# A change to a kernel

A Trainium2 kernel in raw Bass. Each change is traced through the code before it is run; then its result is given, and at the end why.

## The inputs

From the reference program:

~~~python
kernel_name = 'mk_xattn_ffn_d1_seqx_r4_17b2b6'
~~~

The reference program's inputs, by name, type and shape:

~~~text
x: float32 [1, 2048, 256]
ctx_1024: float32 [1, 1601, 256]
L0_xattn_w1: float32 [256, 1024]
L0_xattn_b1: float32 [1024]
L0_xattn_w2: float32 [1024, 256]
L0_xattn_b2: float32 [256]
L0_xattn_g1: float32 [256]
L0_xattn_beta1: float32 [256]
L0_xattn_g2: float32 [256]
L0_xattn_beta2: float32 [256]
L0_xattn_g3: float32 [256]
L0_xattn_beta3: float32 [256]
L0_ffn_wg: float32 [8, 256]
L0_ffn_w1: float32 [8, 512, 256]
L0_ffn_w3: float32 [8, 512, 256]
L0_ffn_w2: float32 [8, 256, 512]
~~~

## The kernel

This version passes the check below. Parts that the changes do not touch are left out, as marked.

~~~python
import numpy as np
import concourse.bass as bass
from concourse import mybir
from contextlib import ExitStack
F32, F16, U32, I32 = mybir.dt.float32, mybir.dt.float16, mybir.dt.uint32, mybir.dt.int32
ALU = mybir.AluOpType
ACT = mybir.ActivationFunctionType
X = mybir.AxisListType.X
P = 128
S, D = 2048, 256
L = 1601
DFF = 1024
NE, NI = 8, 512
TOP = 2
NT = S // P
KD = D // P
NZ = -(-L // P)
ZR = L - (NZ - 1) * P
KF = DFF // P
KI = NI // P
CH = 4 * P
TB = 4
NB = NT // TB
def full_tiles(blocks):
    return -(-(blocks * TB * TOP * P - NE * (P - 1)) // P)
PHASES = ((NB - 2, 0, full_tiles(NB - 2)),
          (NB - 1, full_tiles(NB - 2), full_tiles(NB - 1)),
          (NB, full_tiles(NB - 1), (TOP * S + NE * (P - 1)) // P))
EPS = 1e-5
WS = 64.0
SM = float(D) ** -0.5
MASKED = -60000.0
GS = 1024.0
SELF_SHIFT = -6.0
NP = KD * 2 + KI * D // CH
NJ = (TOP * S + NE * (P - 1)) // P
BL = NT
# ... lines 38 to 44 stand in the diff
def xattn_ffn_moe(nc, x, z, zT, w1, w2, wgT, we, b1, rows, out):
    with ExitStack() as ctx:
        def sb(name, shape, dt=F32):
            return ctx.enter_context(nc.sbuf_tensor(name, shape, dt))
        def sem(name):
            return ctx.enter_context(nc.semaphore(name))
        hrow = nc.dram_tensor("hrow", (S + SPARE * P, 2 * D), F16, kind="Internal").ap()
        ident = sb("ident", [P, P])
        ident16 = sb("ident16", [P, P], F16)
        mask = sb("mask", [P, P], F16)
        tri = sb("tri", [P, P], F16)
        ones = sb("ones", [P, P], F16)
        expo = sb("expo", [P, TB])
        bridge = sb("bridge", [P, 3])
        gap = sb("gap", [P, NJ])
        iota8 = sb("iota8", [P, NE])
        ebase = sb("ebase", [P, NE])
        cuts = sb("cuts", [P, NT])
        cutf = sb("cutf", [P, NT])
        tri8 = sb("tri8", [P, NE, NE])
        jot = sb("jot", [P, NJ])
# ... lines 66 to 72 left out
        arena = sb("arena", [P, NE * NP * 2 * CH], F16)
        ew = arena[:].rearrange("p (n a c) -> p n a c", a=2, c=CH)
        NA = NE * NP * 2 * CH
# ... lines 76 to 81 left out
        FREE0 = -(-NT * (DV + D) // (2 * CH))
        FREE1 = z0 // (2 * CH)
# ... lines 84 to 96 left out
        def row_cols(q, a, c):
            at, w = c * 2 * CH + a * (CH if c < 3 else P), CW[c]
            return prow[:, q, at:at + w]
        def prob_t(q, a, m, r):
            c, k = m // 4, m % 4
            at = q * 2 * NT * P + c * 2 * CH + a * (CH if c < 3 else P) + k * P
            return ph[:r, at:at + P]
        def ybT(u, a, k):
            if u == NB - 1 and a:
                return ph[:, 4096 + k * CH:4096 + (k + 1) * CH]
            return prow[:, k, ROW:ROW + CH] if a else ph[:, k * 2 * NT * P + ROW:k * 2 * NT * P + ROW + CH]
# ... lines 108 to 153 left out
        def q_row(t):
            return stage[:, t % 2, CH:PW].bitcast(F16)[:, :2 * D]
        def inside(buf, at, shape, dt=F32):
            n = int(np.prod(shape[1:]))
            v = buf[:].rearrange("p a b -> p (a b)")[:, at:at + n].bitcast(dt)
# ... lines 159 to 161 left out
        def route(j, at, shape, dt=F32):
            if j == 0:
                return inside(u, at, shape, dt)
            n = int(np.prod(shape[1:]))
            names = " ".join("abc"[:len(shape) - 1])
            return turned[:, at:at + n].bitcast(dt).rearrange(
# ... lines 168 to 178 left out
        def q_home(q, at, shape):
            v = stage[:, q, CH + at:CH + at + int(np.prod(shape[1:]))]
# ... lines 181 to 190 left out
        before = inside(qst, 7 * NJ, [P, NJ], U32)
# ... lines 192 to 206 left out
        def hot_rows(j):
            at = j * TB * TOP * P if j < NB - 1 else 5120
            return ph[:, at:at + TB * TOP * P].rearrange("p (k r) -> p k r", r=P)
# ... lines 210 to 218 left out
        ps = [ctx.enter_context(nc.psum_tensor(f"ps{n}", [P, CH], F32)) for n in range(8)]
        C_CH = -(-L // CH)
        CW = [CH] * (C_CH - 1) + [L - CH * (C_CH - 1)]
        psT = ps[4:6]
        psO = ps[6:8]
        psQ = ps[2:4]
        acc = ps[4:8]
        p16 = probT[:, 1].rearrange("p a t c -> p (a t c)").rearrange("p (s a c) -> p s a c", s=4, a=2)
        names = """vec_in b1_in x_pair x_in0 x_in1 x_in2 x_in3 consts fill_made z_in0 z_in1 z_in2 z_in3 stage_in0 stage_in1 st_hi st_lo
# ... lines 228 to 233 left out
            m_stat m_agg m_var m_rstd m_h m_hhi m_hlo h_t h_tr h_cp h_half r_logit r_lg r_rk r_used r_dl r_exp r_val r_cho r_rank r_run
            h_out x1_out fill_out r_count r_tab r_next r_made r_listed r_list chain links_p
            e_x0 e_x1 e_x2 e_x3 e_a0 e_a1 e_a2 e_a3 e_xtr e_xcp e_up e_sil e_act e_ahi e_alo e_down e_y
# ... lines 237 to 254 left out
        for k in range(KD):
            for a in range(0, DFF, CH):
                pieces.append((w1[k * P:(k + 1) * P, a:a + CH], wide(CH), w1s[:, 0, k, a:a + CH],
                               w1s[:, 1, k, a:a + CH], WS))
# ... lines 259 to 262 left out
        def expert_piece(n):
            return (we[n, :, :] if isinstance(n, int) else we[bass.ds(n, 1), :, :].rearrange("a p c -> p (a c)"),
                    wide(CH), ew[:, n, 0, :], ew[:, n, 1, :], WS)
# ... lines 266 to 273 left out
        def wait(eng, name, n):
            eng.wait_ge(sm[name], n)
# ... lines 276 to 299 left out
        def step_from(i):
            return sum(STEP_PIECES[:i]) + sum(len(CHUNK_PIECES[u]) for t, u in FIRST.items() if t < i)
# ... lines 302 to 306 left out
        def split_chunk(fn, eng, u, f):
            for n, at in enumerate(CHUNK_PIECES[u]):
                if at == f:
                    split_cross(fn, eng, chunk_from(u) + n)
        G_FF = N_SELF + len(cross)
        in_zT = -(-(z0 + 2 * NZ * D) // (2 * CH))
# ... lines 313 to 321 left out
        def rest_place(m):
            n = PLACE_OF[m % PLACES]
            if n < 4:
                return prob[:, 0, n * CH:(n + 1) * CH], f"z_in{n}", 16 * (N_SELF // SLOTS + m // PLACES + 1)
            if n < 6:
                q = (G_FF + n) % 2
                return stage[:, q, :CH], f"stage_in{q}", 16 * ((G_FF - N_SELF + 1 - q) // 2 + 1)
            return prob[:, 1, (n - 6) * CH:(n - 5) * CH], f"x_in{n - 6}", 32
# ... lines 330 to 367 left out
        NG = len(GROUPS)
        LAG = 2
        LAST_OF = [max(n for n, (j, _) in enumerate(GROUPS) if j == b) for b in range(NB)]
        def width_of(parts):
            return sum((TB - t0) * P for _, t0, _ in parts)
        L0_TRANS = {2: 1, 5: 2, 12: 3}
        L0_STATS = {2: 2, 9: 3}
        L0_NORM = {3: 2, 10: 3}
        L0_LOS = {2: 1, 5: 2, 12: 3}
        L0_VLO = {2: 1, 6: 2, 13: 3}
        S_ROWS = {LAST_OF[j] + LAG: j for j in range(NB - 1)}
        S_NORM = {LAST_OF[j] + LAG + 2: j for j in range(NB - 1)}
        FILL_AT = 8
        Q_AT = LAST_OF[2] + 3
        C_EARLY_AT = NG - 3
        SELF_PIECES = {7: 1}
        SELF_PIECES.update({s: 1 + s % 2 for s in range(14, 22)})
        SELF_PIECES.update({s: 2 - s % 2 for s in range(25, 33)})
        SELF_PIECES.update({s: 1 for s in range(33, NG)})
        assert sum(SELF_PIECES.values()) == N_SELF
# ... lines 388 to 395 stand in the diff
            return ps[2 - 2 * k] if u == NB - 1 else psT[k]
        def pv_sum(i):
            return ps[3][:, D:2 * D] if i == NT - 1 else psO[i % 2][:, :D]
        def q_cols(t):
# ... lines 400 to 421 stand in the diff
        def x_bank(n):
            if n < 2:
                return ps[2 - 2 * n][:, D:].bitcast(F16)
            return psT[n % 2][:, D:].bitcast(F16)
        block = ctx.enter_context(nc.Block())
        def store_x1(sp, j, tiles):
            wait(sp, "n_x1", j + 1)
            for n in tiles:
                sp.dma_start(out[n * P:(n + 1) * P, :], y[:, n, :]).then_inc(sm["x1_out"], 16)
        def h_turn(sp, j):
            wait(sp, "m_hlo", j + 1)
            for n in range(2):
                sp.dma_start_transpose(hT[:, 2 * n:2 * n + 2].rearrange("p m a k c -> p (m a k) c"),
                                       hs[:, 2 * n:2 * n + 2].rearrange("p m a d -> p (m a d)")
                                       ).then_inc(sm["h_t"], 16)
        def store_h(sp, j):
            wait(sp, "m_hlo", j + 1)
            sp.dma_start(hrow[j * TB * P:(j + 1) * TB * P, :].rearrange("(m p) c -> p m c", p=P),
                         hs.rearrange("p m a d -> p m (a d)")).then_inc(sm["h_out"], 16)
        @block.sync
        def _(sp):
# ... lines 443 to 487 left out
            for i in range(NT - 1):
# ... lines 489 to 509 left out
                for j, at in enumerate(FIRST_OUT):
                    if i in (at, at + 1):
                        store_x1(sp, j, range(j * TB + 2 * (i - at), j * TB + 2 * (i - at) + 2))
            def act_turn(n):
# ... lines 514 to 516 left out
                wait(sp, "e_alo", n + 1)
# ... lines 518 to 524 left out
            for n in range(NJ):
# ... lines 526 to 529 left out
                if n == H_AT:
# ... lines 531 to 534 left out
        def _(pool):
# ... lines 536 to 633 left out
            def rstd_of(pre, j):
                wait(pool, pre + "var", j + 1)
                g.tensor_tensor(rstd4[:], veps4[:], expo[:], ALU.pow).then_inc(sm[pre + "rstd"], 1)
            def out_scaled(j):
                rstd_of("n_", j)
# ... lines 639 to 673 left out
            def h_norm(j):
                rstd_of("m_", j)
# ... lines 676 to 708 left out
            rstd_of("n_", 2)
# ... lines 710 to 713 left out
            def gather(n):
# ... lines 715 to 719 left out
                wait(pool, "r_list", p + 1)
# ... lines 721 to 739 left out
                    if n % RING != 1:
                        pool.wait_ge(sm[f"e_add{(n - 2) % RING}"], done)
                    g.tensor_tensor(gap[:, n:n + 1], expo[:, 0:1], expo[:, 0:1], ALU.mult)
                wait(pool, "e_y", n + 1)
                g.indirect_dma_start(out[:rows_of(p), :], bass.IndirectOffsetOnAxis(ridx[:, n:n + 1], 0),
                                     ys[:, n % RING, :], None, compute_op=ALU.add
                                     ).then_inc(sm[f"e_add{n % RING}"], 16)
            gather(0)
            gather(1)
            out_adds(2)
            rstd_of("m_", 2)
            gather(2)
            gather(3)
            gather(4)
            rstd_of("n_", NB - 1)
            gather(5)
            gates(2)
            weigh(2)
            issued = 6
            for n in range(NJ):
                for _ in range(MOST):
# ... lines 761 to 770 stand in the diff
            add(NJ - 1)
        @block.scalar
        def _(act_):
            a = nc.scalar
            def copy(o, i):
                return a.activation(o, i, ACT.Copy)
            def l0_his(b):
                for k in range(KD):
                    wait(act_, "l0_tr", KD * b + k + 1)
                    copy(yT[:, 0, k, b * TB:(b + 1) * TB, :],
                         ps[2 + k][:].rearrange("p (m t) -> p m t", m=TB)).then_inc(sm["l0_hi"], 1)
                copy(yvh[:, b * TB:(b + 1) * TB, :D], y[:, b * TB:(b + 1) * TB, :]).then_inc(sm["l0_vhi"], 1)
            def c_exps(t, c):
                q, w = t % 2, CW[c]
                act_.wait_ge(sm["c_bias"], t + 1)
                a.activation(row_cols(q, 0, c), ps[c][:, :w], ACT.Exp, bias=nbias[:, q, :], scale=SM)
                a.activation(ps[c][:, :w], ps[c][:, :w], ACT.Exp, bias=nbias[:, q, :], scale=SM,
                             accum_out=esum[:, q, c:c + 1]).then_inc(sm["c_exp"], 1)
            def q_hi(t):
                if t > 2:
# ... lines 791 to 797 left out
            def s_exps(s):
                w = width_of(GROUPS[s][1])
                wait(act_, "s_scores", s + 1)
                a.activation(p16[:, s % 4, 0, :w], ps[s % 2][:, :w], ACT.Exp, bias=shift[:], scale=SM).then_inc(sm["s_exp"], 1)
                a.activation(ps[s % 2][:, :w], ps[s % 2][:, :w], ACT.Exp, bias=shift[:], scale=SM).then_inc(sm["s_exp"], 1)
# ... lines 803 to 844 left out
            def h_hi(j):
                wait(act_, "m_h", TB * (j + 1))
                if j:
                    wait(act_, "h_out", 16 * j)
                copy(hs[:, :, 0, :], h4).then_inc(sm["m_hhi"], 1)
            def h_copy(j, n):
                wait(act_, "h_tr", 2 * (j - 2) + n + 1)
                copy(hT[:, 2 * n:2 * n + 2].rearrange("p m a k c -> p (m a k c)"),
                     h_bank(j, n)[:].bitcast(F16)).then_inc(sm["h_cp"], 1)
# ... lines 854 to 859 left out
            def ffn(u):
                for f in range(KF):
# ... lines 862 to 866 left out
                    if u == 1 and f == 2:
                        h_hi(0)
                    if u == NB - 1 and f == 6:
                        out_scaled(2)
                    if u > 1:
                        for m in REST_AT[u].get(f, ()):
# ... lines 873 to 884 left out
            h_hi(1)
# ... lines 886 to 894 left out
            def silu(n, q):
                act_.wait_ge(sm["e_up"], n + 1)
                a.activation(sil[:, q, :], ps[2 * q][:], ACT.Silu, scale=1.0 / WS).then_inc(sm["e_sil"], 1)
            def act_hi(n, s):
# ... lines 899 to 901 left out
                copy(arow[:, s, 0, :], ps[2 * (s % 2) + 1][:]).then_inc(sm["e_ahi"], 1)
            def e_step(n, s, nxt=True):
                silu(n, s % 2)
                if nxt:
                    x_copy(n + 1, 1 - s % 2)
                act_hi(n, s)
            def weighted(n, s):
                act_.wait_ge(sm["e_down"], n + 1)
                wait(act_, "r_list", [p for p in range(3) if n >= PHASES[p][1]][-1] + 1)
                if n < RING:
                    wait(act_, "x1_out", 16 * TB * (NB - 2))
                else:
                    act_.wait_ge(sm[f"e_add{s}"], 4 * (n - s))
                a.activation(ys[:, s, :], psO[s % 2][:, :D], ACT.Copy, scale=rgate[:, n:n + 1]).then_inc(sm["e_y"], 1)
            x_copy(0, 0)
            x_copy(1, 1)
            a.activation(shift[:], shift[:], ACT.Silu)
            silu(0, 0)
            h_hi(2)
            x_copy(2, 0)
            act_hi(0, 0)
            silu(1, 1)
            h_copy(2, 0)
            act_hi(1, 1)
            x_copy(3, 1)
            h_copy(2, 1)
            for n in range(2, E_LOOP):
# ... lines 929 to 941 stand in the diff
            copy(actT[:, (NJ - 1) % RING, 0].rearrange("p k c -> p (k c)"),
                 last_bank(0)).then_inc(sm["e_lcp"], 1)
        @block.tensor
        def _(pe):
            t = nc.tensor
            def mm3(o, lhs, rhs, first, last):
                for n, (a, b) in enumerate(PARTS):
                    r = t.matmul(o, lhs(a), rhs(b), start=first and n == 0, stop=last and n == 2)
                return r
            def l0_trans(b):
                if b:
                    wait(pe, "l0_lo", KD * b)
                for m in range(TB):
                    wait(pe, "l0_nrm", TB * b + m + 1)
                    for k in range(KD):
                        r = t.transpose(ps[2 + k][:, m * P:(m + 1) * P], y[:, b * TB + m, k * P:(k + 1) * P], ident[:])
                        if m == TB - 1:
                            r.then_inc(sm["l0_tr"], 1)
            def q_trans(t):
                wait(pe, "s_y", t // TB + 1)
# ... lines 962 to 968 left out
            def c_scores(t_, cs, first=False):
# ... lines 970 to 974 left out
                for c in cs:
# ... lines 976 to 988 left out
                    for k in range(KD):
                        r = mm3(ps[c][:, :w], lambda a: qT[:, q, a, k, :],
                                lambda b: zTs[:, b, k, c * CH:c * CH + w], k == 0, k == KD - 1)
# ... lines 992 to 995 left out
            def first_scores():
                for n, (k, a, b) in enumerate(((0, 0, 0), (1, 0, 0), (0, 0, 1), (0, 1, 0), (1, 0, 1), (1, 1, 0))):
# ... lines 998 to 1001 left out
                    t.matmul(ps[0][:], yT[:, a, k, 0, :], yT[:, b, k, 0:TB, :], start=n == 0, stop=False)
                t.matmul(ps[0][:, :P], ident16[:], mask[:], start=False, stop=True).then_inc(sm["s_scores"], 1)
            def s_scores(s):
# ... lines 1005 to 1008 left out
                for n, (kt, t0, at) in enumerate(parts):
                    o = ps[s % 2][:, at:at + (TB - t0) * P]
# ... lines 1011 to 1014 left out
                    if diag:
                        r = t.matmul(ps[s % 2][:, at:at + P], ident16[:], mask[:], start=False, stop=True)
                r.then_inc(sm["s_scores"], 1)
            def s_pv(s):
                j, parts = GROUPS[s]
                wait(pe, "s_lo", s + 1)
                for kt, t0, at in parts:
                    wait(pe, "l0_vlo", kt // TB + 1)
                    for m in range(t0, TB):
# ... lines 1024 to 1027 left out
                        hi = p16[:, s % 4, 0, at + (m - t0) * P:at + (m - t0 + 1) * P]
                        lo = p16[:, s % 4, 1, at + (m - t0) * P:at + (m - t0 + 1) * P]
# ... lines 1030 to 1060 left out
            def c_pv(i):
# ... lines 1062 to 1066 left out
                else:
                    pe.wait_ge(sm["c_lo"], C_CH * NT)
                    wait(pe, "r_lg", 2)
# ... lines 1070 to 1109 left out
            def down(u, f):
# ... lines 1111 to 1118 left out
                for m in range(TB):
                    r = mm3(ps[4 + m][:, :D], lambda a: hidT[:, a, g % 4, m * P:(m + 1) * P],
# ... lines 1121 to 1125 left out
            def h_trans(j, half):
                wait(pe, "m_hlo", j + 1)
                if j < NB - 1:
                    pe.wait_ge(sm["c_lo"], C_CH * NT)
                for m in range(2):
                    for a in range(2):
                        for k in range(KD):
                            c = (m * 2 * KD + a * KD + k) * P
                            r = t.transpose(h_bank(j, half)[:].bitcast(F16)[:, c:c + P],
                                            hs[:, 2 * half + m, a, k * P:(k + 1) * P], ident16[:])
                r.then_inc(sm["h_tr"], 1)
            def logits(j):
                if j < 2:
                    wait(pe, "h_t", 32 * (j + 1))
                    pe.wait_ge(sm["c_lo"], C_CH * (AFTER_OF[j + 1] + 2))
                else:
                    wait(pe, "h_cp", min(2 * (j - 1), 3))
                if j == NB - 1:
                    wait(pe, "h_half", 1)
                for m in range(TB):
                    for k in range(KD):
                        r = mm3(lg_cols(j)[:, m * NE:(m + 1) * NE], lambda a: hT[:, m, a, k, :],
                                lambda b: wgs[:, b, k, :], k == 0, k == KD - 1)
                r.then_inc(sm["r_logit"], 1)
            def ranks(j):
                wait(pe, "consts", 25)
                wait(pe, "r_cho", j + 1)
                if j:
                    wait(pe, "r_run", j)
                for m in range(TB):
                    n = j * TB + m
                    o = rk_cols(j)[:, m * NE:(m + 1) * NE]
                    r = t.matmul(o, tri[:], cho[:, n, :], start=True, stop=n == 0)
                    for b in range(m):
                        r = t.matmul(o, ones[:], cho[:, j * TB + b, :], start=False, stop=j == 0 and b == m - 1)
                    if j:
                        r = t.matmul(o, ones[:], run[:, j - 1, :], start=False, stop=True)
                r.then_inc(sm["r_rank"], 1)
            def counts(p):
                wait(pe, "r_run", PHASES[p][0])
                t.matmul(count_cols(p), ones[:], run[:, PHASES[p][0] - 1, :], start=True,
                         stop=True).then_inc(sm["r_count"], 1)
            def make_lists(p):
                wait(pe, "r_made", p + 1)
                n = TB * TOP
                for k in range(pairs_of(p)):
                    r = t.matmul(list_cols(p), hot_rows(k // n)[:, k % n, :],
                                 spread(p)[:, k].rearrange("p a n -> p (a n)"),
                                 start=k == 0, stop=k == pairs_of(p) - 1)
                r.then_inc(sm["r_listed"], 1)
            for i in range(NT - 2):
# ... lines 1177 to 1194 left out
                if u:
                    logits(u - 1)
# ... lines 1197 to 1203 left out
                if u:
                    ranks(u - 1)
# ... lines 1206 to 1214 left out
            logits(1)
# ... lines 1216 to 1221 left out
            ranks(1)
            counts(0)
# ... lines 1224 to 1250 left out
            def e_ups(n, q):
                at = expert[n]
                pe.wait_ge(sm["e_xcp"], n + 1)
                if not (isinstance(n, int) and n < 2):
                    pe.wait_ge(sm["e_alo"], n - 1)
                for h in range(2):
                    for k in range(KD):
                        r = mm3(ps[2 * q + h][:], lambda a: xT[:, q, a * KD + k, :],
                                lambda b: ew[:, at + (k * 2 + h), b, :], k == 0, k == KD - 1)
# ... lines 1260 to 1262 left out
            def e_downs(n, s):
                q = s % 2
                at = expert.pop(n)
# ... lines 1266 to 1271 left out
                for k in range(KI):
                    r = mm3(psO[q][:, :D], lambda a: actT[:, s, a, k, :],
                            lambda b: ew[:, at + (2 * KD + k // 2), b, (k % 2) * D:(k % 2 + 1) * D],
# ... lines 1275 to 1279 left out
            make_lists(0)
            up(3, 6)
            down(3, 4)
            up(3, 7)
            down(3, 5)
            wait(pe, "f_lo", KF * NB - 2)
            x_trans(0, 0)
            down(3, 6)
            wait(pe, "f_lo", KF * NB - 1)
            x_trans(1, 1)
            wait(pe, "r_tab", 1)
            expert_of(0)
            down(3, 7)
            wait(pe, "f_lo", KF * NB)
            wait(pe, "st_lo", G_FF + R_UPS)
            wait(pe, "e_xcp", 2)
            e_ups(0, 0)
            wait(pe, "n_u", NT)
            x_trans(2, 2)
            wait(pe, "r_list", 1)
            e_ups(1, 1)
# ... lines 1301 to 1320 stand in the diff
                    routing_read(2)
                if n == BEHIND:
                    wait(pe, "r_lg", NB - 1)
                    wait(pe, "st_lo", G_FF + len(rest))
                if n >= BEHIND:
                    e_downs(n - BEHIND, (n - BEHIND) % RING)
# ... lines 1327 to 1348 stand in the diff
            e_downs(NJ - 3, (NJ - 3) % RING)
            def last_turn():
                for a, done in enumerate(("e_ahi", "e_alo")):
                    wait(pe, done, NJ)
                    for k in range(KI):
                        r = t.transpose(last_bank(a)[:, k * P:(k + 1) * P],
                                        arow[:, (NJ - 1) % RING, a, k * P:(k + 1) * P], ident16[:])
                    r.then_inc(sm["e_ltr"], 1)
            e_downs(NJ - 2, (NJ - 2) % RING)
            last_turn()
            e_downs(NJ - 1, (NJ - 1) % RING)
        @block.vector
        def _(dve):
            v = nc.vector
            links = [0]
            def link(ins):
                links[0] += 1
                ins.then_inc(sm["chain"], 1)
                dve.wait_ge(sm["chain"], links[0])
            def aggregate4(pre, b):
# ... lines 1369 to 1391 left out
            def l0_los(b):
                for k in range(KD):
                    wait(dve, "l0_hi", KD * b + k + 1)
                    v.tensor_tensor(yT[:, 1, k, b * TB:(b + 1) * TB, :],
                                    ps[2 + k][:].rearrange("p (m t) -> p m t", m=TB),
# ... lines 1397 to 1420 left out
            def maxes(pre, q, c, w, scores):
                dve.wait_ge(sm[pre + "scores"], scores)
                v.tensor_reduce(cmax[:, q, c:c + 1], ps[c][:, :w], X, ALU.max).then_inc(sm[pre + "cmax"], 1)
# ... lines 1424 to 1452 left out
            def between(ones_, others):
                for n in range(max(len(ones_), len(others))):
                    for part in (ones_, others):
                        if n < len(part):
                            part[n]()
# ... lines 1458 to 1469 left out
            def s_los(s):
                w = width_of(GROUPS[s][1])
                wait(dve, "s_exp", 2 * (s + 1))
                v.tensor_tensor(p16[:, s % 4, 1, :w], ps[s % 2][:, :w], p16[:, s % 4, 0, :w],
# ... lines 1474 to 1531 left out
            v.memset(prow[:, :, 2 * CH * 3:ROW].rearrange("p q (a c) -> p q a c", a=2)[:, :, :, ZR:], 0.0)
            def c_los(t, c):
                q, w = t % 2, CW[c]
                dve.wait_ge(sm["c_exp"], C_CH * t + c + 1)
                v.tensor_tensor(row_cols(q, 1, c), ps[c][:, :w], row_cols(q, 0, c),
# ... lines 1537 to 1560 left out
            def c_step(i):
# ... lines 1562 to 1572 left out
                between(early[1:], own)
# ... lines 1574 to 1601 left out
            def out_tile(j, m):
# ... lines 1603 to 1605 left out
                v.scalar_tensor_tensor(y[:, n, :], ps[4 + m][:, :D], 1.0 / WS, y[:, n, :],
# ... lines 1607 to 1622 left out
            def first_out(j):
                wait(dve, "n_rstd", j + 1)
                wait(dve, "n_cen", 2 * TB)
                wait(dve, "f_xb", j + 1)
                for m in range(TB):
                    r = v.scalar_tensor_tensor(blk(j, m), blk(j, m), rstd4[:, m:m + 1], xin[:, j % 2, m, :], ALU.mult,
                                               ALU.add)
                r.then_inc(sm["n_x1"], 1)
# ... lines 1631 to 1633 left out
            def x1_aggr(j):
                wait(dve, "m_stat", TB * (j + 1))
                aggregate4("m_", j)
            def h_norm(j):
                if j:
                    wait(dve, "r_logit", j)
                normalise4("m_", lambda m: y[:, j * TB + m, :], lambda m: h4[:, m, :], j, "m_h")
            def h_lo(j):
                wait(dve, "m_hhi", j + 1)
                v.tensor_tensor(hs[:, :, 1, :], h4, hs[:, :, 0, :], ALU.subtract).then_inc(sm["m_hlo"], 1)
            def choose_read(j):
                wait(dve, "r_logit", j + 1)
                if j:
                    dve.wait_ge(sm["c_scores"], C_CH * NT)
                else:
                    dve.wait_ge(sm["c_nrm"], AFTER_OF[1] + 1)
                v.tensor_scalar(logit(j).rearrange("p m e -> p (m e)"), lg_cols(j), 1.0 / WS, None,
                                ALU.mult).then_inc(sm["r_lg"], 1)
            def choose(j):
                wait(dve, "r_lg", j + 1)
                for m in range(TB):
                    r = v.max(top(j)[:, m, :], logit(j)[:, m, :])
                link(r)
                for m in range(TB):
                    r = v.max_index(topi(j)[:, m, :], top(j)[:, m, :], logit(j)[:, m, :])
                link(r)
                if j:
                    wait(dve, "r_exp", j)
                v.tensor_tensor(dl[:], top(j)[:, :, 1], top(j)[:, :, 0], ALU.subtract).then_inc(sm["r_dl"], 1)
                link(v.tensor_copy(topf[:], topi(j)[:, :, 0:TOP]))
                for c in range(TOP):
                    r = v.tensor_tensor(oh(j)[:, c], iota8[:].unsqueeze(1).broadcast_to([P, TB, NE]),
                                        topf[:, :, c].unsqueeze(2).broadcast_to([P, TB, NE]), ALU.is_equal)
                link(r)
                v.tensor_tensor(cho[:, j * TB:(j + 1) * TB, :], oh(j)[:, 0], oh(j)[:, 1], ALU.add).then_inc(sm["r_cho"], 1)
                wait(dve, "r_cho", j + 1)
                link(v.tensor_reduce(bsum, cho[:, j * TB:(j + 1) * TB, :].rearrange("p m e -> p e m"), X, ALU.add))
                if j:
                    v.tensor_tensor(run[:, j, :], run[:, j - 1, :], bsum, ALU.add).then_inc(sm["r_run"], 1)
                else:
# ... lines 1674 to 1680 stand in the diff
            def place(j):
                wait(dve, "r_rk", j + 1)
                b = slice(j * TB, (j + 1) * TB)
                link(v.tensor_tensor(oh(j), oh(j), slot(j).unsqueeze(1).broadcast_to([P, TOP, TB, NE]), ALU.mult))
                link(v.tensor_reduce(slotf.rearrange("p m c -> p c m"), oh(j), X, ALU.add))
                link(v.tensor_copy(sloti, slotf))
                link(v.tensor_scalar(rowi, sloti, P - 1, None, ALU.bitwise_and))
                v.tensor_copy(places[:, b, :], rowi)
                link(v.tensor_tensor(keys[:, b, :], sloti, rowi, ALU.subtract))
            def rows_hot(j):
                b = slice(j * TB, (j + 1) * TB)
                k = TB * TOP
                dve.wait_ge(sm["c_pv"], NT - 1 if j < 2 else NT)
                link(v.tensor_tensor(hot_rows(j), iotaP[:].unsqueeze(1).broadcast_to([P, k, P]),
                                     places[:, b, :].rearrange("p t c -> p (t c)").unsqueeze(2).broadcast_to([P, k, P]),
                                     ALU.is_equal))
            def tiles_hot(p):
                _, n0, n1 = PHASES[p]
                k, n = pairs_of(p), n1 - n0
                dve.wait_ge(sm["c_pv"], NT)
                link(v.scalar_tensor_tensor(hot_tiles(p), tkey[:, n0:n1].unsqueeze(1).broadcast_to([P, k, n]), float(P),
                                            keys.rearrange("p t c -> p (t c)")[:, :k].unsqueeze(2).broadcast_to([P, k, n]),
                                            ALU.mult, ALU.is_equal))
            def spread_vals(p, which=range(3)):
                _, n0, n1 = PHASES[p]
                k, n = pairs_of(p), n1 - n0
                wait(dve, "r_val", PHASES[p][0])
                for a in which:
                    r = v.tensor_tensor(spread(p)[:, :, a, :], hot_tiles(p),
                                        vals[:, a].rearrange("p t c -> p (t c)")[:, :k].unsqueeze(2).broadcast_to([P, k, n]),
                                        ALU.mult)
                if which[-1] == 2:
                    r.then_inc(sm["r_made"], 1)
            def list_read(p):
                _, n0, n1 = PHASES[p]
                wait(dve, "r_listed", p + 1)
                o = list_cols(p).rearrange("p (a n) -> p a n", a=3)
                v.tensor_scalar(rgate[:, n0:n1], o[:, 1, :], 1.0 / (GS * WS), None, ALU.mult)
                if p < 2:
                    link(v.tensor_scalar(ridx[:, n0:n1], o[:, 0, :], -1.0, None, ALU.add))
                else:
                    link(v.scalar_tensor_tensor(padded, o[:, 0, :], 0.0, padi[:, :n1 - n0], ALU.is_equal, ALU.mult))
                    link(v.scalar_tensor_tensor(ridx[:, n0:n1], o[:, 0, :], -1.0, padded, ALU.add, ALU.add))
                v.scalar_tensor_tensor(rgate[:, n0:n1], o[:, 2, :], 1.0 / (GS * WS), rgate[:, n0:n1], ALU.mult,
                                       ALU.add).then_inc(sm["r_list"], 1)
            def table_counts(p):
                wait(dve, "r_count", p + 1)
                if p == 0:
                    for q in range(2):
                        dve.wait_ge(sm[f"c_q{q}"], 16 * ((NT - 5 + q) // 2 + 1))
                cut = cuts if p == 2 else cutf
                v.tensor_tensor(used, count_cols(p).unsqueeze(2).broadcast_to([P, NE, NT]),
                                cut[:].unsqueeze(1).broadcast_to([P, NE, NT]), ALU.is_gt).then_inc(sm["r_used"], 1)
# ... lines 1734 to 1747 left out
            def table_keys(p):
                _, n0, n1 = PHASES[p]
                nj, n = n1 - n0, NE - 1
                pa, ju, at = past[:, :nj, :], jump[:, :nj, :], slice(n0, n1)
                if p:
                    link(v.scalar_tensor_tensor(skip[:, :n], rem[:, :n], -1.0, more[:, :n], ALU.mult, ALU.add))
                else:
                    link(v.tensor_scalar(skip[:], rem[:], -1.0, float(BL), ALU.mult, ALU.add))
                link(v.tensor_tensor(ju, pa, skip[:, :n].unsqueeze(1).broadcast_to([P, nj, n]), ALU.mult))
                link(v.tensor_reduce(tabf[:, 1, at], ju, X, ALU.add))
                if p:
                    link(v.scalar_tensor_tensor(tkey[:, at], tabf[:, 1, at], taken[:, 0:1], jot[:, :nj], ALU.add, ALU.add))
                else:
                    link(v.tensor_tensor(tkey[:, at], tabf[:, 1, at], jot[:, :nj], ALU.add))
            def table_experts(p):
                _, n0, n1 = PHASES[p]
                at = slice(n0, n1)
                link(v.tensor_reduce(tabf[:, 0, at], past[:, :n1 - n0, :], X, ALU.add))
                v.tensor_scalar(tab[:, 0, at], tabf[:, 0, at], float(NP), None, ALU.mult).then_inc(sm["r_tab"], 1)
# ... lines 1767 to 1791 left out
            def rest_los(un, f):
                for m in REST_AT[un].get(f, ()):
                    rest_lo(dve, m)
            for i in range(NT - 2):
# ... lines 1796 to 1814 left out
                if un:
                    h_lo(un - 1)
                split_chunk(split_lo, dve, un, 2)
                for f in range(3, KF):
                    hid_lo(un, f)
                    split_chunk(split_lo, dve, un, f)
                    if un and f == 5:
                        choose_read(un - 1)
# ... lines 1823 to 1825 left out
                if un:
                    place_read(un - 1)
# ... lines 1828 to 1834 left out
            h_lo(1)
# ... lines 1836 to 1850 left out
            choose_read(1)
# ... lines 1852 to 1858 left out
            place_read(1)
            table_counts(0)
# ... lines 1861 to 1879 left out
            table_keys(0)
            hid_lo(3, 2)
            table_experts(0)
# ... lines 1883 to 1885 left out
            tiles_hot(0)
            spread_vals(0)
            centre(2, (0, 1))
            hid_lo(3, 5)
            list_read(0)
# ... lines 1891 to 1907 left out
            def gated(n, q):
                dve.wait_ge(sm["e_sil"], n + 1)
                v.scalar_tensor_tensor(ps[2 * q + 1][:], ps[2 * q + 1][:], 1.0 / WS, sil[:, q, :], ALU.mult,
                                       ALU.mult).then_inc(sm["e_act"], 1)
            def act_lo(n, s):
                dve.wait_ge(sm["e_ahi"], n + 1)
                v.tensor_tensor(arow[:, s, 1, :], ps[2 * (s % 2) + 1][:], arow[:, s, 0, :],
                                ALU.subtract).then_inc(sm["e_alo"], 1)
            def weighted(n, s):
# ... lines 1917 to 1920 left out
                v.tensor_scalar(ys[:, s, :], psO[s % 2][:, :D], rgate[:, n:n + 1], None,
                                ALU.mult).then_inc(sm["e_y"], 1)
            def e_step(n, s, out=None):
                o = n - BEHIND if out is None else out
                gated(n, s % 2)
                weighted(o, o % RING)
                act_lo(n, s)
            j = NB - 1
            gated(0, 0)
            h_lo(2)
            act_lo(0, 0)
            rest_lo(dve, 11)
            gated(1, 1)
            for m in range(TB):
                out_stats(j, m)
            act_lo(1, 1)
            out_moments(j)
            rest_lo(dve, 12)
            for n in range(2, E_LOOP):
                gated(n, n % 2)
                if n == 2:
                    choose_read(2)
                    choose(2)
                if n == 3:
                    place_read(2)
                    table_counts(1)
                if n == 4:
                    table_starts(1)
                if n == 5:
# ... lines 1950 to 1970 stand in the diff
                if n == 3:
                    place(2)
                if n == 4:
                    table_keys(1)
                if n == 5:
# ... lines 1976 to 2003 stand in the diff
                e_step(n, n % RING)
            weighted(NJ - 4, (NJ - 4) % RING)
            e_step(NJ - 1, (NJ - 1) % RING, NJ - 3)
            wait(dve, "e_ltr", 2)
            v.tensor_copy(actT[:, (NJ - 1) % RING, 1].rearrange("p k c -> p (k c)"),
                          last_bank(1)).then_inc(sm["e_lcp"], 1)
            weighted(NJ - 2, (NJ - 2) % RING)
            weighted(NJ - 1, (NJ - 1) % RING)
def kernel(**inputs):
    import concourse.bacc as bacc
    from concourse.bass_utils import run_bass_kernel_spmd
    a = {k: np.asarray(v) for k, v in inputs.items()}
    f = "L0_xattn_"
    ctx_ = a["ctx_1024"][0]
    w13 = np.stack([a["L0_ffn_w1"].transpose(0, 2, 1), a["L0_ffn_w3"].transpose(0, 2, 1)], axis=1)
    w13 = w13.reshape(NE, 2, KD, P, NI).transpose(0, 2, 1, 3, 4).reshape(NE, 2 * KD, P, CH)
    w2t = a["L0_ffn_w2"].transpose(0, 2, 1).reshape(NE, KI // 2, 2, P, D).transpose(0, 1, 3, 2, 4)
    arrays = {
        "x_in": a["x"][0],
        "z_in": ctx_,
# ... lines 2024 to 2027 left out
        "we_in": np.concatenate([w13, w2t.reshape(NE, KI // 2, P, CH)], axis=1).reshape(NE * NP, P, CH),
# ... lines 2029 to 2031 left out
    arrays = {k: np.ascontiguousarray(v) for k, v in arrays.items()}
    nc = bacc.Bacc("TRN2", target_bir_lowering=False, num_devices=1)
    args = [nc.dram_tensor(k, v.shape, mybir.dt.from_np(v.dtype), kind="ExternalInput").ap()
            for k, v in arrays.items()]
# ... lines 2036 to 2039 left out
~~~

## The check

Each version is built for the chip and then run in the instruction-level simulator with its race detector on. The run must end, and the outputs must be finite and agree with the reference within bounds. A version can fail by a data race, a semaphore race, a deadlock, NaN or inf, wrong values, a read of memory that it has not written, or a refusal by the build. The simulator fills memory that was never written with NaN and refuses most reads of bytes that still belong to an earlier tile. The race detector takes semaphore waits and drains, with what follows from them, as order. Queue order serves between TensorE's matmuls and transposes, except in the row-tile case below; on another engine it does not order a compute instruction's write after an earlier compute instruction's read, whatever the distance. It also counts as data races, when nothing orders them, two engines on one PSUM bank and 32-partition quadrant, reads included; two matmuls from different row tiles of one tiling mode into one bank and quadrant; and two Pool instructions in which different Q7 cores both read or both write the same 16 partitions, the cores being counted from each operand's start partition. A wait on an engine's compute instruction covers its earlier compute instructions. Most reads of SBUF or PSUM bytes last written under another tensor's name are refused, padding included.

## Change 1, to the kernel above

~~~diff
--- before.py
+++ after.py
@@ -38,7 +38,7 @@
 PW = 832
 PARTS = ((0, 0), (0, 1), (1, 0))
 RING, AHEAD, BEHIND = 4, 8, 3
-GATHERS_FROM = {1: 4, 2: 11}
+GATHERS_FROM = {1: 4, 2: 10}
 MOST = 2
 SPARE = 4
 WARM, WARM_ON = 10, 3
@@ -388,8 +388,8 @@
         def pieces_at(s):
             n = sum(SELF_PIECES[b] for b in SELF_PIECES if b < s)
             return range(n, n + SELF_PIECES.get(s, 0))
-        H_AT, LOGITS_AT, RANKS_AT = 10, 11, 12
-        LISTS_AT = {7: 1, RANKS_AT + 3: 2}
+        H_AT, LOGITS_AT, RANKS_AT = 9, 10, 11
+        LISTS_AT = {6: 1, RANKS_AT + 3: 2}
         E_LOOP = 17
         ACT_END = 14
         def psY(u, k):
@@ -400,22 +400,26 @@
             return psQ[t][:, P:P + D] if t < 2 else psT[0][:, :D]
         def psU(f):
             return ps[f % 3]
-        def spare(n):
-            return 2 - 2 * (n % 2)
+        def behind(n):
+            return psT[n % 2]
         def h_bank(j, half):
-            return psO[half] if j == 2 else ps[spare(H_AT) + half]
+            if j == 2:
+                return psO[half]
+            return ps[3 - 2 * ((H_AT + 1) % 2)] if half else behind(H_AT)
         def lg_cols(j):
             if j < 2:
                 return ps[3][:, P:P + TB * NE]
-            return (psO[0] if j == 2 else ps[spare(LOGITS_AT)])[:, :TB * NE]
+            return (psO[0] if j == 2 else behind(LOGITS_AT))[:, :TB * NE]
         def rk_cols(j):
             if j < 2:
                 return ps[3][:, P + TB * NE:P + 2 * TB * NE]
-            return (psO[1] if j == 2 else ps[spare(RANKS_AT) + 1])[:, :TB * NE]
+            return (psO[1] if j == 2 else behind(RANKS_AT))[:, :TB * NE]
         def count_cols(p):
-            return (ps[3], psO[1], ps[spare(RANKS_AT)])[p][:, CH - NE:]
+            if p == 2:
+                return behind(RANKS_AT)[:, TB * NE:(TB + 1) * NE]
+            return (ps[3], psO[1])[p][:, CH - NE:]
         def list_cols(p):
-            bank = ps[3] if p == 0 else ps[spare([n for n in LISTS_AT if LISTS_AT[n] == p][0])]
+            bank = ps[3] if p == 0 else behind([n for n in LISTS_AT if LISTS_AT[n] == p][0])
             return bank[:, :3 * (PHASES[p][2] - PHASES[p][1])]
         def last_bank(a):
             return ps[2 - 2 * ((NJ - 1) % 2) + a][:].bitcast(F16)[:, :CH]
@@ -761,10 +765,10 @@
                     if n and issued < min(NJ, n + AHEAD) and n >= GATHERS_FROM.get(phase_of(issued), 0):
                         gather(issued)
                         issued += 1
+                if n == 4:
+                    rstd_of("m_", NB - 1)
                 if n:
                     add(n - 1)
-                if n == 4:
-                    rstd_of("m_", NB - 1)
                 if n == LOGITS_AT - 3:
                     gates(NB - 1)
                     weigh(NB - 1)
@@ -929,13 +933,13 @@
                 silu(n, n % 2)
                 if n > 2:
                     x_copy(n + 1, 1 - n % 2)
-                if n == H_AT:
-                    h_copy(NB - 1, 0)
-                if n == H_AT - 1:
-                    h_hi(NB - 1)
                 act_hi(n, n % RING)
                 if BEHIND <= n < ACT_END:
                     weighted(n - BEHIND, (n - BEHIND) % RING)
+                if n == H_AT - 1:
+                    h_hi(NB - 1)
+                if n == H_AT:
+                    h_copy(NB - 1, 0)
             for n in range(E_LOOP, NJ):
                 e_step(n, n % RING, n + 1 < NJ)
             wait(act_, "e_ltr", 1)
@@ -1301,20 +1305,27 @@
             h_trans(2, 0)
             h_trans(2, 1)
             x_trans(3, 3)
-            def halves_read():
-                wait(pe, "h_cp", 3)
-                wait(pe, "h_half", 1)
             def routing_read(j):
                 wait(pe, "r_rk", j + 1)
                 wait(pe, "r_used", j - (NB - 3) + 1)
-            def e_step(n, s, nxt=True, between=None, banks=None):
+            def e_step(n, s, nxt=True):
                 q = s % 2
-                if banks:
-                    banks()
+                if n == H_AT + 2:
+                    wait(pe, "h_half", 1)
                 e_ups(n, q)
-                if between:
+                if n == 2:
+                    wait(pe, "e_alo", 2)
+                    logits(2)
+                if n == H_AT + 1:
                     wait(pe, "e_alo", n)
-                    between()
+                    h_trans(NB - 1, 1)
+                    wait(pe, "h_cp", 3)
+                if n == LOGITS_AT + 1:
+                    wait(pe, "r_lg", NB)
+                if n == RANKS_AT + 1:
+                    routing_read(NB - 1)
+                if n - 1 in LISTS_AT:
+                    wait(pe, "r_list", LISTS_AT[n - 1] + 1)
                 if nxt:
                     x_trans(n + 1, (s + 1) % RING)
                 if n == BEHIND + 1:
@@ -1327,22 +1338,19 @@
                 if n == BEHIND:
                     ranks(2)
                     counts(1)
+                if n == H_AT:
+                    h_trans(NB - 1, 0)
+                if n == LOGITS_AT:
+                    logits(NB - 1)
+                if n == RANKS_AT:
+                    ranks(NB - 1)
+                    counts(2)
+                if n in LISTS_AT:
+                    make_lists(LISTS_AT[n])
                 if n == NJ - 2:
                     e_downs(NJ - 4, (NJ - 4) % RING)
-            def h_pair(j):
-                h_trans(j, 0)
-                h_trans(j, 1)
-            def routed(j):
-                ranks(j)
-                counts(j - (NB - 3))
-            work = {2: lambda: logits(2), H_AT: lambda: h_pair(NB - 1), LOGITS_AT: lambda: logits(NB - 1), RANKS_AT: lambda: routed(NB - 1)}
-            read = {H_AT: lambda: halves_read(), LOGITS_AT: lambda: wait(pe, "r_lg", NB),
-                    RANKS_AT: lambda: routing_read(NB - 1)}
-            for at, p in LISTS_AT.items():
-                work[at] = lambda p=p: make_lists(p)
-                read[at] = lambda p=p: wait(pe, "r_list", p + 1)
             for n in range(2, E_LOOP):
-                e_step(n, n % RING, n > 2, work.get(n), read.get(n - 1))
+                e_step(n, n % RING, n > 2)
             for n in range(E_LOOP, NJ - 1):
                 e_step(n, n % RING)
             e_ups(NJ - 1, (NJ - 1) % 2)
@@ -1674,7 +1682,7 @@
                     v.tensor_copy(run[:, j, :], bsum).then_inc(sm["r_run"], 1)
             def place_read(j):
                 wait(dve, "r_rank", j + 1)
-                if 0 < j < NB - 1:
+                if j:
                     wait(dve, "r_count", j)
                 v.tensor_tensor(slot(j), rk_cols(j).rearrange("p (m e) -> p m e", m=TB),
                                 ebase[:].unsqueeze(1).broadcast_to([P, TB, NE]), ALU.add).then_inc(sm["r_rk"], 1)
@@ -1950,21 +1958,16 @@
                     rows_hot(2)
                 if n == 6:
                     centre(j, (0, 1))
-                if LISTS_AT.get(n) == 1:
-                    list_read(1)
-                if n == H_AT - 1:
-                    h_lo(j)
-                if n == H_AT:
+                if n == 7:
+                    first_out(j)
+                if n == H_AT + 1:
                     wait(dve, "h_tr", 4)
                     v.tensor_copy(hT[:, 2:4].rearrange("p m a k c -> p (m a k c)"),
                                   h_bank(j, 1)[:].bitcast(F16)).then_inc(sm["h_half"], 1)
-                if n == LOGITS_AT:
-                    choose_read(j)
-                if n == RANKS_AT:
-                    place_read(j)
-                    table_counts(2)
-                if LISTS_AT.get(n) == 2:
-                    list_read(2)
+                if n == 12:
+                    table_keys(2)
+                if n == 13:
+                    spread_vals(2, (1,))
                 if n >= ACT_END:
                     weighted(n - BEHIND, (n - BEHIND) % RING)
                 act_lo(n, n % RING)
@@ -1976,28 +1979,33 @@
                     tiles_hot(1)
                     spread_vals(1)
                 if n == 6:
+                    list_read(1)
+                    table_experts(1)
                     centre(j, (2, 3))
-                    table_experts(1)
                 if n == 7:
-                    first_out(j)
                     for m in range(TB):
                         x1_stats(j, m)
                     x1_aggr(j)
                 if n == 8:
                     h_norm(j)
                     table_rest(1)
+                    h_lo(j)
                 if n == LOGITS_AT:
+                    choose_read(j)
                     choose(j)
                 if n == RANKS_AT:
+                    place_read(j)
+                    table_counts(2)
                     place(j)
                     table_starts(2)
-                if n == RANKS_AT + 1:
-                    table_keys(2)
+                if n == 12:
+                    tiles_hot(2)
+                    spread_vals(2, (0,))
+                if n == 13:
                     rows_hot(j)
-                if n == RANKS_AT + 2:
-                    tiles_hot(2)
-                    spread_vals(2)
-                if n == RANKS_AT + 3:
+                    spread_vals(2, (2,))
+                if n == 14:
+                    list_read(2)
                     table_experts(2)
                     table_rest(2)
             for n in range(E_LOOP, NJ - 1):
~~~

### Trace

1. Hunks in order.
- `GATHERS_FROM` phase 2 starts at Pool trip 10, was 11.
- `H_AT, LOGITS_AT, RANKS_AT` become 9, 10, 11; `LISTS_AT` becomes {6: 1, 14: 2}.
- `spare` goes and `behind(n)` = `psT[n % 2]` (ps[4], ps[5]) comes; `h_bank`, `lg_cols`, `rk_cols`, `count_cols`, `list_cols` move banks.
- Pool: `rstd_of("m_", 3)` goes ahead of `add(3)`.
- ACT: `h_hi(3)` and `h_copy(3, 0)` go behind `weighted`.
- PE: the lambdas become inline waits; the routing work moves behind `e_downs`; the halves of `h_trans` are split over trips 9 and 10.
- DVE: `place_read` waits `r_count` for every j above 0; `list_read`, `h_lo`, `choose_read`, `place_read` move behind `act_lo`; `first_out` moves ahead of it; `spread_vals(2)` is split.

2. Constants. NT = 16, NB = 4, NJ = 39; PHASES = (2,0,9), (3,9,17), (4,17,39). `e_ups(n)` uses ps[0], ps[1] for even n and ps[2], ps[3] for odd n. `x_bank(n)` for n ≥ 2 is the upper half of ps[4 + n % 2]. Down products use ps[6], ps[7].

3. `make_lists(1)` at the end of PE trip 6 writes `behind(6)` = ps[4], columns 0 to 23. Does anything else touch ps[4] then? `x_trans(6)` filled it, and `x_copy(6)` read it before `e_ups(6)`, which has `pe.wait_ge(sm["e_xcp"], n + 1)`. `x_trans(7)` of this trip goes to ps[5]. DVE reads the list at trip 6 after `act_lo(6)`. PE trip 7 has `n - 1 in LISTS_AT`, so it waits `r_list` 2 before `x_trans(8)` writes ps[4]. Its operands: `r_made` 2 comes from `spread_vals(1)` at DVE trip 5. No overlap is left.

4. `h_trans(3, 0)` at the end of trip 9 fills all of ps[5] (8 × 128 fp16 = 2 KiB), x's half included. `x_trans(9)` was there and `e_xcp` 10 precedes `e_ups(9)`; `x_trans(10)` is in ps[4]. ACT's `h_copy(3, 0)` waits `h_tr` 2*(3-2)+0+1 = 3, which is this transpose. PE trip 10 does `wait(pe, "h_cp", 3)` before `x_trans(11)` rewrites ps[5]. ACT issues its `h_copy` at the end of trip 9, before `x_copy(11)`, so nothing waits backwards.

5. `h_trans(3, 1)`: ps[3 - 2*(10 % 2)] = ps[3]. Are `e_ups(9)`'s results there dead? `gated(9)` and `act_hi(9)` use ps[3], and `act_lo(9)` reads it last after `e_ahi` 10. PE has `wait(pe, "e_alo", n)` with n = 10, which is `act_lo(9)`. DVE at trip 10 waits `h_tr` 4 (two from block 2, two here), copies, and raises `h_half`. `e_ups(11)`, the next writer of ps[3], is behind `n == H_AT + 2` and its wait on `h_half` 1. DVE holds `act_lo(10)` behind this copy, but PE needs only `e_alo` 10 for the transpose, so there is no cycle.

6. The producer of hs for block 3. DVE trip 8: `act_lo(8)`, `h_norm(3)`, `table_rest(1)`, `h_lo(3)`. ACT trip 8: `act_hi(8)`, `weighted(5)`, `h_hi(3)`. `act_lo(8)` needs `act_hi(8)`, which precedes ACT's wait on `m_h`; `h_lo` needs `m_hhi`, raised after `h_norm`. Order holds both ways. The overwrite of hs comes after `h_trans(2)`: ACT has passed `h_copy(2, 1)` with `h_tr` 2, and `h_out` 48 covers the store. The removed `halves_read` waits have their places in steps 4 and 5.

7. `logits(3)` at the end of trip 10: `behind(10)` = ps[4][:, :32]. It waits `h_cp` 3 and `h_half` 1 itself. `x_copy(10)` is over by `e_xcp` 11, and `x_trans(11)` sits in ps[5]. DVE's `choose_read(3)` reads at trip 10; PE trip 11 waits `r_lg` 4 before `x_trans(12)` returns to ps[4]. The first-matmul flag clears bits, not data, over the bank (the Trainium skill, PSUM), and no open sum lives there.

8. `ranks(3)` and `counts(2)` at the end of trip 11 share ps[5]: columns 0 to 31 and 32 to 39. Could DVE read ranks while the count matmul writes the bank? The Trainium skill's PSUM page counts that as a collision. `place_read(3)` now has `if j: wait(dve, "r_count", j)`, so 3, and the third increment is `counts(2)`. For j = 1 and 2 the values 1 and 2 are raised by counts(0) and counts(1), as for the old condition. Groups run one after another in disjoint columns, so cleared bits harm no finished data. PE trip 12 runs `routing_read(3)`: `r_rk` 4 and `r_used` 3 precede `x_trans(13)` into ps[5].

9. `make_lists(2)`, trip 14: ps[4], 66 columns, below the half. `r_list` 3 is waited at trip 15 before `x_trans(16)`. Its inputs: `table_keys(2)` at 12 is linked before `tiles_hot(2)`; `spread_vals(2, (0,))`, then `(1,)`, then `rows_hot(3)`, then `(2,)`, the only one with `which[-1] == 2`. `r_made` 3 therefore covers all three parts and `rows_hot`. The reader of spread(1), `make_lists(1)`, is covered by `r_listed` 2. Where hot_tiles(2) and spread(2) lie stands in omitted lines.

10. Pool, by hand. Gathers up to 5 precede the loop. Trip 1 issues 6, 7; trip 2 issues 8; trip 4 issues 9, 10, waiting `r_list` 2 (DVE trip 6). Then `rstd_of("m_", 3)` waits `m_var` 4 from DVE trip 7. Can trip 7 finish without `add(3)`? `x_trans(8)` needs gather 8, and `weighted(4)` needs add(0). Both are issued. `add(3)` is first needed by `weighted(7)` at ACT trip 10; `h_norm(3)` at DVE trip 8 gets `m_rstd` 4 already, so Pool passes on.

11. Trip 5 issues 11, 12; trip 6 issues 13; trip 7 issues 14, then add(6), then `gates(3)` (LOGITS_AT - 3 = 7), which waits on `choose(3)` of DVE trip 10. That needs gathers ≤ 11 and add(3): issued. Trips 8 and 9 issue 15, 16 and add(7), add(8). Trip 10 issues gather(17), which waits `r_list` 3 from DVE trip 14. Up to there, `weighted(11)` needs add(7) and `x_trans(15)` needs gather 15, so no cycle. `weighted(13)` at trip 16 needs add(9), freed after trip 14.

12. `rstd4` rewritten by Pool: its reader `first_out(3)` precedes `m_var` 4 on DVE. `first_out(3)` before `act_lo(7)` waits `n_rstd` 4 (Pool, before gather 5), `n_cen` 8 and `f_xb` 4; the increment of `f_xb` is in omitted lines. Block 3's copies rewrite `hT` only after `h_tr` 3 and 4, issued after `logits(2)` on PE. SP's work at `n == H_AT` needs `m_hlo` 4 from DVE trip 8; its body is not printed.

13. Weighing. Every rebanked access meets a wait on both sides, counts agree, and no cycle appears. The riskiest new access is `h_trans(3, 0)` over the whole of ps[5], closed by `wait(pe, "h_cp", 3)` before `x_trans(11)`; next is the shared bank of ranks and counts, closed by `if j:`. Residual doubt lies in unseen aliases of spread(2) and hot_tiles(2). The forecast is a pass.

Verdict before the run: it passes the check (chance of passing: 82 in 100).

### Result

The version passed the check. It also gave the right result on a Trainium2 chip.

## Why change 1 passed

A near version failed with a data race:

~~~text
PsumBankConflict: PSUM bank conflict (core 0): DVE READ(ps5) and the earlier PE WRITE(ps5) both use PSUM bank 5, partitions 0-31, and nothing orders them: the earlier instruction is PE instruction #2858 and engine DVE is only synchronized with PE instructions through #2857.
Prior Instruction I-7443 :  PE Matmult wait:S[r_run]>=4 out=[dt.float32@ps5_set+32:[[512, 128], [1, 8]]] in=[dt.float16@qst_set+968:[[1024, 128], [1, 8]], dt.float16@ones_set:[[128, 128], [1, 128]]] start_tensor_calc=True stop_tensor_calc=True tile_size=(128, 128) tile_position=(0, 0)  update:S[r_count]++1
[cut]
~~~

From that version to this one:

~~~diff
--- before.py
+++ after.py
@@ -1683,5 +1683,5 @@
             def place_read(j):
                 wait(dve, "r_rank", j + 1)
-                if 0 < j < NB - 1:
+                if j:
                     wait(dve, "r_count", j)
                 v.tensor_tensor(slot(j), rk_cols(j).rearrange("p (m e) -> p m e", m=TB),
~~~

The easiest place to break was ps[5] at trip 11. There `ranks(NB - 1)` and `counts(2)` follow each other on TensorE, and after the change both write `behind(RANKS_AT)`: ranks in columns 0 to 31, counts in 32 to 39. Before the change they had separate banks: `ps[spare(RANKS_AT) + 1]`, that is ps[3], and `ps[spare(RANKS_AT)]`, ps[2]. So `place_read(3)` needed no wait on the count.

`if j:` makes `place_read(3)` wait for `r_count` 3, the increment attached to the `counts(2)` matmul.

The near version kept `if 0 < j < NB - 1:`, which skips j = 3. Its message names the PE write at `ps5_set+32` with `r_count++1`, instruction #2858, while DVE was synchronized only through #2857. `r_rank` covers ranks, not the matmul behind it. The message names only "DVE READ(ps5)"; that this is `place_read(3)` is likely. `table_counts(2)` waits on `r_count` itself.

The rule is that two engines may not touch one bank and quadrant unordered, even in disjoint columns. It is in the check's text, the message and the Trainium skill's PSUM page. In the passing kernel the old condition protected j = 1 and 2, whose counts share the ranks bank, and separate banks protected j = 3.

The trace in hindsight. The forecast was right, and step 8 decided it: it asked exactly the near version's question and closed it with `if j:` and the value 3. Step 11's "That needs gathers ≤ 11 and add(3)" goes beyond the printed lines, which show ACT's trip-9 `weighted(6)` needing add(2); the point is harmless, since add(3) is issued at Pool trip 4.

Step 9 left open where `spread(2)` and `hot_tiles(2)` lie. Step 12 rested on the unprinted increment of `f_xb` and SP's body at `n == H_AT`, and step 11 on the unprinted body of `gates`. The simulator's pass settles these for its checks; the chip gave a right result separately.

To carry over. When a change moves two TensorE results into one PSUM bank and quadrant, check that the reader of the first also waits for the second's completion, or that the second waits for that reader, even where their columns are disjoint.
